# A change to a kernel

A Trainium2 kernel in raw Bass. Each change is traced through the code before it is run; then its result is given, and at the end why.

## The inputs

From the reference program:

~~~python
kernel_name = 'mk_decoder_preln_d1_seqx_r4_1f12a7'
~~~

The reference program's inputs, by name, type and shape:

~~~text
x: float32 [4, 1024, 256]
ctx_1024: float32 [4, 77, 256]
itok_BxS_1_4095: int32 [4, 1024]
L0_attn_in_proj_w: float32 [1024, 256]
L0_attn_conv_w: float32 [512, 1, 4]
L0_attn_x_proj_w: float32 [96, 512]
L0_attn_dt_proj_w: float32 [512, 64]
L0_attn_dt_proj_b: float32 [512]
L0_attn_A_log: float32 [512, 16]
L0_attn_D: float32 [512]
L0_attn_out_proj_w: float32 [256, 512]
L0_xattn_Wq: float32 [256, 256]
L0_xattn_bq: float32 [256]
L0_xattn_Wk: float32 [256, 256]
L0_xattn_bk: float32 [256]
L0_xattn_Wv: float32 [256, 256]
L0_xattn_bv: float32 [256]
L0_xattn_Wo: float32 [256, 256]
L0_xattn_bo: float32 [256]
L0_ffn_gate_w: float32 [8, 256]
L0_ffn_gate_up_w: float32 [8, 2048, 256]
L0_ffn_down_w: float32 [8, 256, 1024]
~~~

## The kernel

This version passes the check below. Parts that the changes do not touch are left out, as marked.

~~~python
import numpy as np
import concourse.bass as bass
from concourse import mybir
from collections import namedtuple
from contextlib import ExitStack
F32, BF16, I32, U32 = mybir.dt.float32, mybir.dt.bfloat16, mybir.dt.int32, mybir.dt.uint32
ACT = mybir.ActivationFunctionType
ALU = mybir.AluOpType
AXX = mybir.AxisListType.X
P = 128
BANK = 512
EPS = 1e-5
# ... lines 13 to 16 left out
STEPS = PAIRS + SINGLES
# ... lines 18 to 22 left out
STATE_MAP = [
# ... lines 24 to 27 left out
        ("m_ident", 128), ("m_wconv", 16), ("m_negA", 64), ("m_dvec", 8), ("m_xd_bias", 8), ("m_stats", 24),
        ("m_mv", 8), ("m_rstd", 8), ("m_nmean", 8), ("m_tail", 16), ("m_tail_sum", 16), ("m_tail_tmp", 16),
# ... lines 30 to 36 stand in the diff
        ("t_mv1", 8), ("t_mv2", 8), ("t_rstd1", 8), ("t_rstd2", 8), ("t_nmr2", 8), ("t_nmax", 16), ("t_total", 16), ("t_rtotal", 16),
        ("t_route", 56), ("t_rec", 128), ("t_lg", 32), ("t_cand", 32), ("t_where", 32), ("t_both", 32),
# ... lines 39 to 84 left out
MAP, ARENA = offsets()
ATTEND_AT = {(-1, 60): range(-16, -9), (0, 0): (-9,), (0, 6): (-8,), (0, 21): (-7,), (0, 22): (-6,), (0, 23): (-5,),
             (0, 24): (-4,), (0, 51): (-3,), (0, 53): (-2,), (0, 55): (-1,)}
Weights = namedtuple("Weights", "w1 w2 meta w1_loaded w2_loaded meta_loaded load_w1 load_w2 load_meta")
# ... lines 89 to 95 stand in the diff
    N = a_log.shape[1]
    R = dtproj_w.shape[0]
    KD = DM // P
    KE = ED // P
    CT = BANK
    TI = CT // P
    HALVES = T // CT
    NCH = NB * HALVES
    STEPS = N * KE
    TOTAL = NCH * STEPS
    ONE_ROW, C0, B0 = R, R + 32, R + 32 + N
    A_RING, BXT, HC = 6, 3, 4
# ... lines 108 to 111 left out
    G = 4
# ... lines 113 to 115 left out
    with ExitStack() as ctx:
        def sem(name):
            return ctx.enter_context(nc.semaphore(name))
# ... lines 119 to 151 left out
        ps = ctx.enter_context(nc.psum_tensor("m_ps", [P, 8, BANK], F32))
        parts = attention(sem, ident, ps)
        Y, BX, J = 0, 4, 6
        x_loaded, w_in_loaded, consts = sem("m_x_loaded"), sem("m_w_in_loaded"), sem("m_consts")
# ... lines 156 to 170 left out
        scan_done, hc_done, y_done, carried = sem("m_scan_done"), sem("m_hc_done"), sem("m_y_done"), sem("m_carried")
        d_done, gated = sem("m_d_done"), sem("m_gated")
# ... lines 173 to 179 stand in the diff
        RSTD_AT = 61
        APPLY_AT = 63
# ... lines 182 to 193 left out
        UT_AT = (43, 45, 46, 48)
        OUT_AT = (50, 55)
        XT_OUT_AT = (2, 2)
        YT_OUT_AT = (22, 23, 24, 25)
        XP_OUT_AT = 33
# ... lines 199 to 218 stand in the diff
                      "BT": (Y + 1,), "DT": (J, J + 1, BX, BX + 1), "UT": (Y, J, J + 1, Y + 1)}
        first_emptied = {kind: sem(f"m_first_{kind.lower()}") for kind in first_bank}
        def bank(kind, c, i=0):
            return ps[:, J + bank_of[kind][i] if c or kind not in first_bank else first_bank[kind][i], :]
        def wait_emptied(eng, kind, c, i=0):
            if c == 0 and kind in first_bank:
                eng.wait_ge(first_emptied[kind], i + 1)
            else:
                eng.wait_ge(emptied[bank_of[kind][i]], nth[kind, c, i] + 1)
        def empties(ins, kind, c, i=0):
            ins.then_inc(first_emptied[kind] if c == 0 and kind in first_bank else emptied[bank_of[kind][i]], 1)
        def rows_of_pool(row):
            return row // N * len(POOL_STATES) + sum(n < row % N for n in POOL_STATES)
        def wait_bxT(eng, row):
            eng.wait_ge(bxT_ready, TI * (row - rows_of_pool(row)))
            if rows_of_pool(row):
                eng.wait_ge(bxT_made, TI * rows_of_pool(row))
# ... lines 236 to 245 left out
        def _(sp):
# ... lines 247 to 250 left out
            for dst, src in [(wconv[:], conv_w.rearrange("(c p) k -> p c k", p=P)),
# ... lines 252 to 257 left out
                sp.dma_start(dst, src).then_inc(consts, 16)
            def c_rows(h):
                return c_rows_dram[(h + 1) // HALVES, :, ((h + 1) % HALVES) * CT:((h + 1) % HALVES + 1) * CT]
            def load_c(h, g):
                if h >= 0:
                    sp.wait_ge(hc_done, (STEPS * h + (g + 1) * G * KE) // 2)
                src = c_rows(h)[g * G:(g + 1) * G, :]
                sp.dma_start(c_bc[:, g * G:(g + 1) * G, :],
                             src.unsqueeze(0).to_broadcast([P, G, CT])).then_inc(cb_loaded[g], 16)
            for h in range(-1, NCH + 1):
# ... lines 268 to 271 left out
                if h == NCH - 1:
                    sp.wait_ge(z_done, TI * NCH)
                    sp.wait_ge(ut_done, KE * NCH)
                    sp.wait_ge(dt_done, KE * NCH)
                    sp.wait_ge(a_ready, STEPS * (NCH - 1))
                    wait_bxT(sp, N * (NCH - 1))
                    sp.wait_ge(x1_stored, 16 * 2)
                    parts.load_constants(sp)
                if has_e:
# ... lines 281 to 286 stand in the diff
                    sp.wait_ge(c_stored, 16 * (h + 2))
                    for g in range(NG - 1):
                        load_c(h, g)
                if has_e:
                    wait_emptied(sp, "OUT", h - 1, 1)
                    wait_emptied(sp, "OUT", h - 1, 0)
# ... lines 293 to 295 left out
            sp.wait_ge(x1_stored, 16 * NCH)
            parts.keep_chunks(sp)
        @block.gpsimd
        def _(pool):
# ... lines 300 to 305 left out
            def tail_sums(c):
# ... lines 307 to 312 left out
                for k in range(1, TAIL):
# ... lines 314 to 318 left out
                    p.tensor_tensor(tail_sum[:, :, 0:some], tail_sum[:, :, 0:some], tail_tmp[:, :, 0:some],
                                    ALU.add).then_inc(tail_step, 1)
            def scale_u(k):
                c, n, i = k // STEPS, k % STEPS // KE, k % KE
                row = k // KE
                if n not in POOL_STATES:
                    return
                if i == 0:
                    if n == POOL_STATES[0]:
                        wait_emptied(pool, "UT", c, KE - 1)
                        wait_emptied(pool, "UT", c, KE - 2)
                        wait_emptied(pool, "BT", c)
                    if row >= BXT:
                        pool.wait_ge(bx_done, KE * (row - BXT) + KE)
                p.tensor_tensor(bxT[:, row % BXT, i, :], uT[c % 2][:, i, :],
                                bT[:, c % 2, i, n:n + 1].to_broadcast([P, ED]), ALU.mult).then_inc(bxT_made, 1)
            def pair(k):
# ... lines 336 to 344 left out
                p.tensor_tensor(hc_ring[:, k % HC, :, :], h_ring[:, n % 2, e:e + 2, :],
                                c_bc[:, n, :].unsqueeze(1).to_broadcast([P, 2, CT]), ALU.mult).then_inc(hc_done, 1)
# ... lines 347 to 385 left out
        def _(act):
# ... lines 387 to 398 left out
            def scale_u(k):
                c, n, i = k // STEPS, k % STEPS // KE, k % KE
                row = k // KE
# ... lines 402 to 414 left out
            def softplus_ln(c, e):
                act.wait_ge(exp_done, KE * c + e + 1)
                a.activation(delta[c % 2][:, e, :], delta[c % 2][:, e, :], ACT.Ln, bias=1.0).then_inc(ln_done, 1)
# ... lines 418 to 430 left out
            def opening():
# ... lines 432 to 442 left out
                act.wait_ge(consts, N_CONST)
# ... lines 444 to 466 left out
            def slot(h, s, at, has_p, has_s, has_e):
                if h == -1 and s == 0:
                    opening()
                if 0 <= at + AHEAD < TOTAL:
                    a_step(at + AHEAD)
                if 0 <= at + AHEAD + KE < TOTAL:
                    scale_u(at + AHEAD + KE)
                c = h + 1
                if s == RSTD_AT and h != -1 and h + 2 < NCH:
                    root(h + 2)
                if has_p:
                    for i in range(KD):
# ... lines 479 to 484 stand in the diff
                            if i == 0 and h >= 2:
                                act.wait_ge(out_done, 2 * (h - 1))
                            emptying("YT", h - 1, i, yt_done, KE * (h - 1) + i + 1, ygT[:, i, :])
# ... lines 488 to 521 left out
        def _(dve):
            v = nc.vector
            def scan(k):
                c, n, e = k // STEPS, k % STEPS // KE, k % KE
                row = k // KE
                dve.wait_ge(a_ready, k + 1)
                dve.wait_ge(bx_done, k + 1)
                if k >= 2 * KE:
                    dve.wait_ge(hc_done, (k - 2 * KE) // 2 + 1)
# ... lines 531 to 536 left out
                v.tensor_tensor_scan(h_ring[:, n % 2, e, :], a_ring[:, k % A_RING, :], ps[:, BX + k % 2, :], initial,
                                     ALU.mult, ALU.add).then_inc(scan_done, 1)
            def keep_tail(c, e):
                v.tensor_copy(tail[:, e, :], bank("IN", c, e)[:, CT - TAIL:CT])
            def conv(c, e, k):
                done = TAIL * (KE * c + e) - KE if c else (TAIL - 1) * e - 1
                src, tap = bank("IN", c, e), TAIL - k
                if k == 0:
                    dve.wait_ge(in_done, KE * c + e + 1)
                    dve.wait_ge(d_done, KE * (c - 1) + e + 1)
# ... lines 547 to 554 left out
                ins = v.scalar_tensor_tensor(out=xc[:, e, k:CT], in0=src[:, 0:CT - k], scalar=wconv[:, e, tap:tap + 1],
# ... lines 556 to 573 left out
            def bound(c, e):
# ... lines 575 to 577 left out
                v.tensor_scalar(delta[c % 2][:, e, :], bank("DT", c, e), EXP_LIMIT, None, ALU.min).then_inc(bounded, 1)
            def delta_out(c, e):
                dve.wait_ge(ln_done, KE * c + e + 1)
                empties(v.tensor_tensor(delta[c % 2][:, e, :], bank("DT", c, e), delta[c % 2][:, e, :], ALU.max),
                        "DT", c, e)
# ... lines 583 to 585 left out
            def opening():
                dve.wait_ge(consts, N_CONST)
# ... lines 588 to 602 left out
            def slot(h, s, at, has_p, has_s, has_e):
# ... lines 604 to 616 left out
                if has_e and s in GATE_AT:
                    dve.wait_ge(y_done, STEPS * h)
                    dve.wait_ge(z_silu, h)
                    for i in (0, 1) if s == GATE_AT[0] else (2, 3):
                        z = zT[(h - 1) % 2][:, i, :]
                        v.tensor_tensor(z, ps[:, Y + i, :], z, ALU.mult).then_inc(gated, 1)
                if has_p:
# ... lines 624 to 632 left out
                    for e in range(KE):
                        if s == BOUND_AT[e]:
# ... lines 635 to 640 stand in the diff
                            dve.wait_ge(out_done, 2 * (h - 1) + i + 1)
                            dve.wait_ge(res_loaded, 16 * h)
                            r = x_res[:, 2 * i:2 * i + 2, :]
                            empties(v.tensor_tensor(r, bank("OUT", h - 1, i).rearrange("p (i d) -> p i d", d=DM), r,
                                                    ALU.add), "OUT", h - 1, i)
            slots(slot, parts.dve_program(dve))
        @block.tensor
        def _(pe):
            t = nc.tensor
            def begin(kind, c, i=0):
                if (kind, c, i) in nth and nth[kind, c, i]:
                    pe.wait_ge(emptied[bank_of[kind][i]], nth[kind, c, i])
                return bank(kind, c, i)
            def turned(out, src, done):
                for i in range(TI):
                    last = t.transpose(out[:, i * P:(i + 1) * P], src(i), ident[:])
                last.then_inc(done, 1)
            def bx(k):
                row, e = k // KE, k % KE
                if e == 0:
                    wait_bxT(pe, row + 1)
# ... lines 662 to 664 left out
            def y(k):
                c, n, e = k // STEPS, k % STEPS // KE, k % KE
                pe.wait_ge(hc_done, k // 2 + 1)
                for i in range(TI):
                    if n == 0 and e == 0 and c > 0:
                        pe.wait_ge(gated, TI * (c - 1) + i + 1)
                    last = t.matmul(ps[:, Y + i, e * P:(e + 1) * P], hc_ring[:, k // 2 % HC, e % 2, i * P:(i + 1) * P],
                                    ident[:], is_transpose=True, start=(n == 0 and e == 0), stop=(n == N - 1),
                                    skip_group_check=True)
                last.then_inc(y_done, 1)
            def d_term(c, e):
                if c == 0 and e == 0:
                    pe.wait_ge(diag_ready, KE)
                for i in range(TI):
                    last = t.matmul(ps[:, Y + i, e * P:(e + 1) * P], xc[:, e, i * P:(i + 1) * P], diag[:, e, :],
                                    start=False, stop=False, skip_group_check=True)
                last.then_inc(d_done, 1)
# ... lines 682 to 684 left out
            def project_x(c, e, k):
# ... lines 686 to 689 left out
                last = t.matmul(out, w_in[:, k, e * P:(e + 1) * P], xnT[:, k, :], start=(k == 0), stop=(k == KD - 1))
                if k == KD - 1:
                    last.then_inc(in_done, 1)
            def project_z(c, i, k):
                out = begin("Z", c, i) if k == 0 else bank("Z", c, i)
                last = t.matmul(out, xnT[:, k, i * P:(i + 1) * P], w_in[:, k, ED:2 * ED], start=(k == 0),
                                stop=(k == KD - 1))
                if k == KD - 1:
                    last.then_inc(z_done, 1)
            def project_xc(c, k):
                if c == 0 and k == 0:
                    pe.wait_ge(consts, N_CONST)
# ... lines 702 to 705 left out
                last = t.matmul(bank("XP", c), w_x[:, k, :], xc[:, k, :], start=(k == 0), stop=(k == KE - 1))
                if k == KE - 1:
                    last.then_inc(xp_done, 1)
# ... lines 709 to 717 left out
            def opening():
# ... lines 719 to 736 left out
                for e in range(KE):
                    if e == KE - 1:
                        wait_emptied(pe, "BT", 0)
                    turn_u(0, e)
            def slot(h, s, at, has_p, has_s, has_e):
# ... lines 742 to 760 left out
                if has_p:
                    for i in range(KD):
                        if s == XT_AT[i]:
                            turn_x(c, i)
                    for e in range(KE):
# ... lines 766 to 771 stand in the diff
                            if e == 0:
                                pe.wait_ge(gated, TI * h)
                            turned(begin("YT", h - 1, e), lambda j: zT[(h - 1) % 2][:, j, e * P:(e + 1) * P], yt_done)
# ... lines 775 to 789 left out
                if has_e:
                    for i in range(TI):
                        for k in range(KE):
                            if s == OUT_AT[i // 2] + 2 * (i % 2) + k // 2:
                                if i == 0 and k == 0:
                                    wait_emptied(pe, "YT", h - 1, KE - 1)
                                if i % 2 == 0 and k == 0:
                                    begin("OUT", h - 1, i // 2)
                                last = t.matmul(bank("OUT", h - 1, i // 2)[:, i % 2 * DM:(i % 2 + 1) * DM],
                                                ygT[:, k, i * P:(i + 1) * P], w_out[:, k, :], start=(k == 0),
                                                stop=(k == KE - 1))
                                if i % 2 == 1 and k == KE - 1:
                                    last.then_inc(out_done, 1)
            pe.wait_ge(w_in_loaded, 32)
            turn = parts.pe_program(pe)
            def attend(g):
                if g == ATTEND_AT[0, 6][0]:
                    pe.wait_ge(scan_done, TOTAL)
                if g == -1:
                    pe.wait_ge(gated, TI * NCH)
# ... lines 810 to 814 left out
def attention_parts(nc, place, weights, sem, ident, ps, experts, x1, ctx_t, pos, wq, wk, wv, wo, bq, bk, bv, bo, head_mask_c, v_mask_c,
                    inv_freq_c, gate_w, rank_c, route_c, rec_c, blank_c, steps_c, x2, xn2, spare, slots, tables):
    NBR, T, DM = x1.shape
    M = ctx_t.shape[1] // NBR
    NH, HD, E = 16, 16, gate_w.shape[1]
    HP = NH // 2
    KD = DM // P
    CH = BANK
    TI = CH // P
    NC = NBR * T // CH
    CB = T // CH
    HM = HP // 2 * M
# ... lines 827 to 834 stand in the diff
    C3 = TWO_PI - C1 - C2
    ROUND = 1.5 * 2 ** 23
    PI_IN = 3.1415925
    CAP = NBR * T
    NT = NC * TI
    HT = 2 * TI
    TOTAL = HT * NC
    HALVES = 2 * NC
    FIRST = -2 * HT
    P_RING, T_RING = 3, 3
    START, ANGLES = -HT, -HT - 3
# ... lines 846 to 849 left out
    xa = [place(f"t_xa{n}", [P, TI, DM]) for n in range(X_RING)]
    wq_sb, wk_sb, wv_sb, wo_sb = (place(f"t_{n}", [P, KD, DM]) for n in ("wq", "wk", "wv", "wo"))
# ... lines 852 to 858 stand in the diff
    ang, turns, sin_t, cos_t, tmp_t = (place(f"t_trig{i}", [P, NC * TI, HD // 2]) for i in range(5))
# ... lines 860 to 863 left out
    xn, xnT = place("t_xn", [P, TI, DM]), place("t_xnT", [P, KD, CH])
    q_in, q_rot = place("t_q", [P, TI, DM]), place("t_q_rot", [P, TI, DM])
    rope_a, rope_b = place("t_rope_a", [P, TI, NH, HD // 2]), place("t_rope_b", [P, TI, NH, HD // 2])
    qT, probs = place("t_qT", [P, 2, KD, CH]), place("t_probs", [P, P_RING, TI, HP * M])
    nmax, total, rtotal = (place(f"t_{n}", [P, 2, HP]) for n in ("nmax", "total", "rtotal"))
# ... lines 869 to 882 left out
    passed, hops = place("t_passed", [1, STEPS, E]), place("t_hops", [1, STEPS, E])
# ... lines 884 to 891 stand in the diff
    ln2, log2, rstd2_ready, xn2_ready = sem("t_ln2"), sem("t_log2"), sem("t_rstd2_ready"), sem("t_xn2_ready")
# ... lines 893 to 901 left out
    rk_done, rstep, placed, scattered = sem("t_rk_done"), sem("t_rstep"), sem("t_placed"), [sem("t_scattered0"), sem("t_scattered1")]
# ... lines 903 to 910 stand in the diff
                [("OUT", 1, -1), ("QT", 1, 1)]]
# ... lines 912 to 914 left out
    nth = {job: n for n, job in enumerate(job for g in range(FIRST, TOTAL) for job in jobs(g))}
    C5, C6, C7 = NC - 3, NC - 2, NC - 1
    nth["RK", C5, 0] = len(nth)
    def wait_emptied(eng, kind, c, i=0):
        eng.wait_ge(emptied, nth[kind, c, i] + 1)
# ... lines 920 to 927 left out
    def products(g):
        half, at = g // TI, g % TI
        found = [(half - 2, 3)] if at == 0 else [(half - 2, 4)] if at == 1 else \
            [(half - 1, 0), (half - 1, 1)] if at == 2 else [(half - 1, 2)]
# ... lines 932 to 938 stand in the diff
        return probs[:, g // TI % P_RING, g % TI, :].rearrange("p (h m) -> p h m", m=M)
    def scores_of(g):
        two = ps[:, S_BANK + 2 * (g % 2):S_BANK + 2 * (g % 2) + 2, 0:HM]
        return two.rearrange("p a (h m) -> p a h m", m=M)
    job_bank = ps[:, J_BANK, :]
    LATE = {("OUT", C7, 0): (0, 0), ("NT", C6, 0): (0, 1), ("LG", C6, 0): (0, 2), ("NT", C7, 0): (0, 3), ("LG", C7, 0): (0, 4),
            ("OUT", C7, 1): (1, 0), ("NT", C6, 1): (1, 1), ("NT", C7, 1): (1, 2), ("RK", C6, 0): (1, 3), ("RK", C7, 0): (1, 4)}
    LATE_IN_J = 1 + max(n for b, n in LATE.values() if b == 0)
    def late_bank(kind, c, i=0):
        return ps[:, (J_BANK, T_BANK + 1)[LATE[kind, c, i][0]], :]
    def wait_late(eng, kind, c, i=0):
        b, n = LATE[kind, c, i]
        eng.wait_ge(late[b], n + 1)
    def late_emptied(ins, kind, c, i=0):
# ... lines 953 to 955 left out
    ex = experts(ps, S_BANK, (O_BANK, J_BANK), (J_BANK, T_BANK), tabled, exp_done, o_evac, late[0], LATE_IN_J, tr_evac,
                 emptied, nth["RK", C5, 0], TOTAL, HALVES, UNITS, scattered, 2 * NT)
# ... lines 958 to 961 left out
    def load_constants(sp):
# ... lines 963 to 971 stand in the diff
                          (wq_sb[:], wq.rearrange("(c p) e -> p c e", p=P)),
                          (bq_bc[:], bq.unsqueeze(0).to_broadcast([P, DM])),
                          (wo_sb[:], wo.rearrange("(c p) e -> p c e", p=P)),
                          (gw_sb[:], gate_w.rearrange("(c p) e -> p c e", p=P)),
                          (bo_bc[:], bo.unsqueeze(0).to_broadcast([P, DM])),
                          (rank_w[:], rank_c), (route[:], route_c), (rec[:], rec_c), (steps[:], steps_c)])):
            for dst, src in pairs:
# ... lines 979 to 984 stand in the diff
        sp.wait_ge(zeroed, 1)
        for rows in spare:
            sp.dma_start(rows, zero_rows[:]).then_inc(blanked, 16)
        def keep_x2(c):
            if c < NC - 1:
                wait_emptied(sp, "OUT", c, 1)
            else:
                wait_late(sp, "OUT", c, 0)
                wait_late(sp, "OUT", c, 1)
# ... lines 994 to 1017 left out
        sp.wait_ge(s_done, TOTAL)
# ... lines 1019 to 1022 left out
        sp.wait_ge(pv_done, UNITS * HALVES)
# ... lines 1024 to 1038 left out
            weights.load_meta(sp, s)
        ex.sp(sp)
# ... lines 1041 to 1047 stand in the diff
        def mask_values(b):
            for u in range(UNITS):
                mask_value(b, u)
        def normalise(g):
            pool.wait_ge(recip_done, g + 1)
            tt(probs_of(g), probs_of(g), rtotal[:, g % 2, :].unsqueeze(2).to_broadcast([P, HP, M]),
               ALU.mult).then_inc(norm_done, 1)
        def half(t, n):
            return t[:].rearrange("p i (h d) -> p i h d", d=HD)[:, :, :, n * HD // 2:(n + 1) * HD // 2]
# ... lines 1057 to 1101 left out
        def slot(g):
# ... lines 1103 to 1105 left out
            if g == START:
                nc.gpsimd.memset(zero_rows[:], 0.0).then_inc(zeroed, 1)
                pool.wait_ge(consts, N_CONST)
# ... lines 1109 to 1116 left out
            if 0 <= c < NC and q == 1:
                pool.wait_ge(xn_ready, TI * c + TI)
                tt(xa[c % X_RING][:], xa[c % X_RING][:], bo_bc[:].unsqueeze(1).to_broadcast([P, TI, DM]),
                   ALU.add).then_inc(bo_added, 1)
# ... lines 1121 to 1133 left out
    def act_program(act):
# ... lines 1135 to 1145 left out
        def exps(g):
            act.wait_ge(max_done, g + 1)
            half = g // TI
            if half >= P_RING and g % TI == 0:
                act.wait_ge(tr_done, UNITS * (half - P_RING) + UNITS)
            src, dst = scores_of(g), probs_of(g)
            for h in range(HP):
                last = a.activation(dst[:, h, :], src[:, h // (HP // 2), h % (HP // 2), :], ACT.Exp,
                                    bias=nmax[:, g % 2, h:h + 1])
            last.then_inc(exp_done, 1)
        def turned(h, u):
            k, n = UNITS * h + u, ROWS[u]
# ... lines 1158 to 1160 left out
            a.activation(pT[0:n, k % T_RING, :], ps[0:n, T_BANK + k % 2, :], ACT.Copy).then_inc(tr_evac, 1)
        def head_out(h):
            act.wait_ge(pv_done, UNITS * h + UNITS)
# ... lines 1164 to 1175 stand in the diff
            a.activation(cos_t[:], tmp_t[:], ACT.Sin).then_inc(sin_done, 1)
            a.preload_act_table_set(EXP_LN)
# ... lines 1178 to 1224 left out
        def slot(g):
            if g == TOTAL:
# ... lines 1227 to 1233 stand in the diff
                exps(g)
            for h, u in units(g):
# ... lines 1236 to 1262 left out
    def dve_program(dve):
# ... lines 1264 to 1267 left out
        def angles():
            dve.wait_ge(angle_consts, N_ANGLE)
# ... lines 1270 to 1272 left out
            step(v.tensor_scalar(turns[:], ang[:], 1 / TWO_PI, ROUND, ALU.mult, ALU.add), 3)
            step(v.tensor_scalar(turns[:], turns[:], ROUND, None, ALU.subtract), 4)
            for n, part in enumerate((C1, C2, C3)):
                step(v.scalar_tensor_tensor(out=ang[:], in0=turns[:], scalar=-part, in1=ang[:],
                                            op0=ALU.mult, op1=ALU.add), 5 + n)
# ... lines 1278 to 1280 left out
            step(v.tensor_scalar(tmp_t[:], tmp_t[:], np.pi / 2, None, ALU.add), 10)
# ... lines 1282 to 1296 stand in the diff
            for i in range(TI):
# ... lines 1298 to 1300 left out
            v.tensor_scalar(rstd[:], mv[:, :, 1], EPS, None, ALU.add).then_inc(chain, 1)
# ... lines 1302 to 1368 left out
        def place(c):
            dve.wait_ge(rk_done, c + 1)
            v.tensor_tensor(base[:, c % 2, :], rank_bank(c)[:, E * TI:E * TI + E],
                            base[:, (c + 1) % 2, :] if c else index_cap, ALU.add)
            then(v.tensor_tensor(where[:], rank_bank(c)[:, 0:E * TI].rearrange("p (e i) -> p e i", e=E),
                                 over_i(base[:, (c + 1) % 2, :] if c else index_cap), ALU.add))
            then(v.tensor_tensor(at[:], one[:], where[:].unsqueeze(1).to_broadcast([P, 2, E, TI]), ALU.mult))
            if c <= C5:
                v.sem_inc(emptied, 1)
            else:
                v.sem_inc(late[LATE["RK", c, 0][0]], 1)
            then(v.reduce_sum(pos_f32[:], at[:].rearrange("p k e i -> p k i e"), AXX))
            if c >= 2:
                dve.wait_ge(scattered[c % 2], 16 * 2 * TI * (c // 2))
            v.tensor_copy(pos_u[:, c % 2, :, :], pos_f32[:]).then_inc(placed, 1)
# ... lines 1384 to 1466 left out
            late_emptied(v.tensor_tensor(x, late_bank("OUT", c, i).rearrange("p (i d) -> p i d", d=DM), x, ALU.add),
                         "OUT", c, i)
# ... lines 1469 to 1473 left out
        def drain():
# ... lines 1475 to 1483 left out
            wait_late(dve, "OUT", C7, 0)
            wait_late(dve, "OUT", C7, 1)
# ... lines 1486 to 1508 left out
        def slot(g):
# ... lines 1510 to 1514 left out
            if g == START:
                dve.wait_ge(consts, N_CONST)
# ... lines 1517 to 1524 left out
            for kind, k, i in jobs(g):
                if kind == "Q":
# ... lines 1527 to 1529 left out
                    v.tensor_tensor(q_in[:, 2 * i:2 * i + 2, :], job_bank.rearrange("p (i d) -> p i d", d=DM),
                                    bq_bc[:].unsqueeze(1).to_broadcast([P, 2, DM]), ALU.add).then_inc(emptied, 1)
                if kind == "OUT":
# ... lines 1533 to 1535 left out
                    v.tensor_tensor(x, job_bank.rearrange("p (i d) -> p i d", d=DM), x, ALU.add).then_inc(emptied, 1)
                if kind == "LG":
# ... lines 1538 to 1546 stand in the diff
                if q == 3:
                    dve.wait_ge(x_loaded, 16 * (c + 3))
# ... lines 1549 to 1557 left out
            if q == 7 and 0 <= c - 1 < NC:
                wait_emptied(dve, "OUT", c - 1, 1)
# ... lines 1560 to 1567 left out
            if q == 0 and 0 <= c - 2 < NC:
                shift(c - 2, nmr2, mv2, rstd2, rstd2_ready, nmr2_ready)
# ... lines 1570 to 1597 stand in the diff
            last.then_inc(done, 1)
        def projected(i, src, w, done, bank=job_bank):
            for n in range(2):
                tile = 2 * i + n
                for m in range(KD):
                    last = t.matmul(bank[:, n * DM:(n + 1) * DM], src(m)[:, tile * P:(tile + 1) * P],
                                    w[:, m, :], start=(m == 0), stop=(m == KD - 1))
            last.then_inc(done, 1)
        def logits(bank):
            for j in range(TI):
                for m in range(KD):
                    last = t.matmul(bank[:, j * E:(j + 1) * E], xn2T[:, m, j * P:(j + 1) * P], gw_sb[:, m, :],
                                    start=(m == 0), stop=(m == KD - 1))
            last.then_inc(lg_done, 1)
        def ranks(c):
            pe.wait_ge(chosen, c + 1)
            bank, flat = rank_bank(c), upto[:].rearrange("p e i -> p (e i)")
# ... lines 1615 to 1642 left out
        def scores(g):
# ... lines 1644 to 1648 left out
            for n in range(2):
                last = t.matmul(ps[:, S_BANK + 2 * (g % 2) + n, 0:HM], qT[:, c % 2, hf, i * P:(i + 1) * P],
                                k_blk[:, hf, c // CB, n * HM:(n + 1) * HM], start=True, stop=True)
            last.then_inc(s_done, 1)
        def turn(h, u):
# ... lines 1654 to 1658 left out
            for i in range(TI):
                last = t.transpose(ps[0:n, T_BANK + k % 2, i * P:(i + 1) * P],
                                   probs[:, h % P_RING, i, u * P:u * P + n], ident[:])
            last.then_inc(tr_done, 1)
        def times_v(h, u):
            k, n = UNITS * h + u, ROWS[u]
            b = h // 2 // CB
# ... lines 1666 to 1673 stand in the diff
                     start=(u == 0), stop=(u == UNITS - 1)).then_inc(pv_done, 1)
        steps_of = ex.pe(pe)
        def late_job(kind, c, i=0):
# ... lines 1677 to 1681 left out
            else:
                pe.wait_ge(tr_evac, UNITS * HALVES)
            bank = late_bank(kind, c, i)
# ... lines 1685 to 1736 left out
        def slot(g):
            if g == TOTAL:
                return drain()
            if g == -1:
                pe.wait_ge(k_blocks, KD * HP)
            if 0 <= g + 1 < TOTAL:
# ... lines 1743 to 1746 left out
            ahead = 1 if g < TOTAL else 0
            for kind, c, i in todo[:ahead]:
                job(kind, c, i)
            for h, u in products(g):
# ... lines 1751 to 1763 stand in the diff
    E, D, F2 = gate_up_w.shape
    KD, KF = D // P, F2 // 2 // P
    NSLOT = slots.shape[0]
# ... lines 1767 to 1781 left out
    def load_meta(sp, s):
        row = sp.value_load(tables[0:1, 1, s:s + 1], min_val=0, max_val=NSLOT - 2 * P)
# ... lines 1784 to 1787 left out
def experts_parts(nc, place, sem, ident, weights, xn2, tables, out, ps, gu_at, y_at, x_at, tabled, exp_done, o_evac, late_j,
# ... lines 1789 to 1791 left out
    _, E, KF, D = w2.shape
    F = KF * P
    KD = D // P
# ... lines 1795 to 1833 left out
    def pool_program(pool):
# ... lines 1835 to 1859 left out
    def act_program(act):
# ... lines 1861 to 1879 left out
    def dve_program(dve):
# ... lines 1881 to 1889 left out
        def down(s):
# ... lines 1891 to 1893 left out
            for i, tile in enumerate(tiles_of(s)):
                last = nc.vector.tensor_scalar(y[:, s % 2, i, :], y_bank(s)[:, i * D:(i + 1) * D],
# ... lines 1896 to 1905 left out
    def pe_program(pe):
        t = nc.tensor
        def turn_x(s):
# ... lines 1909 to 1916 left out
            for c in range(KD):
                for i in range(n):
                    last = t.transpose(x_bank(s)[:, (c * n + i) * P:(c * n + i + 1) * P],
                                       xg[:, s % X_RING, i, c * P:(c + 1) * P], ident[:])
            last.then_inc(x_turned, 1)
        def gate_up(s, g):
# ... lines 1923 to 1931 left out
            for f in range(n):
                for which in range(2):
                    lo = which * F + (g * n + f) * P
                    for c in range(KD):
                        last = t.matmul(gu_bank(s, g, which)[:, f * wide:(f + 1) * wide],
# ... lines 1937 to 1939 left out
        def down(s):
# ... lines 1941 to 1951 left out
            for i in range(len(tiles_of(s))):
                for f in range(KF):
                    last = t.matmul(y_bank(s)[:, i * D:(i + 1) * D], hT[:, s % 2, f, i * P:(i + 1) * P],
# ... lines 1955 to 1968 left out
def decoder_layer(nc, a, out):
    NB, T, DM = a["x"].shape
# ... lines 1971 to 1973 left out
    NT = NTOK // P
    c_rows = nc.dram_tensor("c_rows", (NB, N, T), F32).ap()
    x1 = nc.dram_tensor("x1", (NB, T, DM), F32).ap()
# ... lines 1977 to 1979 left out
    with ExitStack() as ctx:
        tables = ctx.enter_context(nc.sbuf_tensor("tables", [1, 3, STEPS], I32))
        start = -(-nc.sbuf_base // 32) * 32
        ctx.enter_context(nc.sbuf_tensor("arena", [P, ARENA], F32))
        def place(name, shape, dt=F32):
            return nc.alloc_sbuf_tensor_at(name, shape, dt, offset=start + 4 * MAP[name])
        def sem(name):
            return ctx.enter_context(nc.semaphore(name))
# ... lines 1988 to 1992 left out
            return attention_parts(nc, place, weights, sem, ident, ps, experts, x1, a["ctx_t"], a["pos"], a["wq"], a["wk"], a["wv"], a["wo"],
                                   a["bq"], a["bk"], a["bv"], a["bo"], a["head_mask"], a["v_mask"], a["inv_freq"],
                                   a["gate_w"], a["rank_w"], a["route"], a["rec"], a["blank"], a["steps"], x2,
                                   xn2[0:NTOK, :], (xn2[NTOK:NTOK + P, :], out[NTOK:NTOK + P, :]), slots, tables)
        mamba_phase(nc, place, ident, a["x"], a["in_w"], a["conv_w"], a["xproj_w"], a["dtproj_w"], a["dtproj_b"], a["a_log"],
                    a["d_vec"], a["out_w"], a["ident"], c_rows, x1, attention)
def kernel(**inputs):
# ... lines 2000 to 2002 left out
    B, T, D = i["x"].shape
    ED, _, KC = i["L0_attn_conv_w"].shape
    N = i["L0_attn_A_log"].shape[1]
    E = i["L0_ffn_gate_w"].shape[0]
    HD = 16
    NTOK = B * T
    NT = NTOK // P
# ... lines 2010 to 2012 left out
    M = i["ctx_1024"].shape[1]
    G = -(-(P // HD) * M // P)
    v_rows = (np.arange(G) * P + np.arange(P)[:, None]) // M
    arrays = dict(
# ... lines 2017 to 2020 left out
        ctx_t=i["ctx_1024"].reshape(-1, D).T, pos=i["itok_BxS_1_4095"].reshape(NT, P).T,
# ... lines 2022 to 2024 left out
        v_mask=(v_rows[:, :, None] == np.arange(P // HD)).astype(f32),
# ... lines 2026 to 2043 left out
~~~

## The check

Each version is built for the chip and then run in the instruction-level simulator with its race detector on. The run must end, and the outputs must be finite and agree with the reference within bounds. A version can fail by a data race, a semaphore race, a deadlock, NaN or inf, wrong values, a read of memory that it has not written, or a refusal by the build. The simulator fills memory that was never written with NaN and refuses most reads of bytes that still belong to an earlier tile.

## Change 1, to the kernel above

~~~diff
--- before.py
+++ after.py
@@ -30,7 +30,7 @@
         ("m_bT", 128), ("m_carry", 64),]
 ATTENTION_MAP = {
     "m_w_in": [
-        ("t_xa0", 1024), ("t_xa1", 1024), ("t_ctx_rep", 1848), ("t_wq", 512), ("t_wk", 512), ("t_wv", 512),
+        ("t_xa0", 1024), ("t_xa1", 1024), ("t_ctx", 616), ("t_v_rows", 1024), ("t_wq", 512), ("t_wk", 512), ("t_wv", 512),
         ("t_wo", 512), ("t_bq", 256), ("t_bv", 256), ("t_bo", 256), ("t_kT", 616), ("t_trig0", 256), ("t_trig1", 256),
         ("t_trig2", 256), ("t_trig3", 256), ("t_trig4", 256), ("t_gw", 16), ("t_bk", 8), ("t_mask", 8),
         ("t_inv_freq", 8), ("t_v_mask", 40), ("t_pos_i", 32), ("t_pos_f", 32), ("t_stats1", 24), ("t_stats2", 24),
@@ -89,7 +89,7 @@
 Experts = namedtuple("Experts", "sp pool act dve pe")
 Steps = namedtuple("Steps", "turn_x gate_up down rest")
 PoolSteps = namedtuple("PoolSteps", "gather scatter rest")
-Parts = namedtuple("Parts", "load_constants keep_chunks pool_program act_program dve_program pe_program first last")
+Parts = namedtuple("Parts", "load_constants spread_values fill fill_out_act fill_out_dve keep_chunks pool_program act_program dve_program pe_program first last")
 def mamba_phase(nc, place, ident, x, in_w, conv_w, xproj_w, dtproj_w, dtproj_b, a_log, d_vec, out_w, ident_c, c_rows_dram, x1, attention):
     NB, T, DM = x.shape
     ED, KC = conv_w.shape
@@ -173,7 +173,7 @@
         N_CONST = 16 * 9
         LN = 2 * TI + 2
         bank_of = {"XT": (0, 1), "IN": (0, 1, 0, 1), "YT": (0, 0, 0, 0), "Z": (1, 0, 1, 0), "XP": (1,),
-                   "BT": (0,), "DT": (1, 0, 1, 0), "UT": (1, 0, 1, 0), "OUT": (1, 0)}
+                   "BT": (0,), "DT": (1, 0, 1, 0), "UT": (1, 0, 1, 0), "OUT": (1, 0), "KV": (0, 1, 0, 1)}
         LN_AT = (52, 52, 53, 54)
         AGGR_AT = 60
         EPS_AT = 60
@@ -199,20 +199,22 @@
         BT_OUT_AT = 34
         UT_OUT_AT = (44, 45, 47, 49)
         Z_OUT_AT = (27, 28, 61, 63)
+        KV_AT = (28, 32, 36, 40)
+        KV_OUT_AT = (30, 34, 39, 43)
         OUT_OUT_AT = (54, 59)
         BOUND_AT = (35, 36, 40, 41)
         DT_OUT_AT = (38, 39, 43, 44)
         EXP_AT = (36, 37, 41, 42)
         LN1_AT = (37, 38, 42, 43)
         fill_at = {"XT": XT_AT, "IN": IN_AT, "YT": YT_AT, "Z": Z_AT, "XP": (XP_AT,), "BT": (BT_AT,), "DT": DT_AT,
-                   "UT": UT_AT, "OUT": OUT_AT}
+                   "UT": UT_AT, "OUT": OUT_AT, "KV": KV_AT}
         order = sorted(((kind, i) for kind, at in fill_at.items() for i in range(len(at))),
                        key=lambda f: fill_at[f[0]][f[1]])
         nth, fills = {}, [0, 0]
         for h in range(0, NCH + 1):
             for kind, i in order:
-                c = h - 1 if kind in ("YT", "OUT") else h + 1
-                if 0 <= c < NCH:
+                c = h - 1 if kind in ("YT", "OUT") else h if kind == "KV" else h + 1
+                if 0 <= c < NCH and (kind != "KV" or h == NCH - 1):
                     nth[kind, c, i] = fills[bank_of[kind][i]]
                     fills[bank_of[kind][i]] += 1
         first_bank = {"XT": (J, J + 1), "IN": (Y, Y + 1, Y + 2, Y + 3), "Z": (J, J + 1, Y + 2, Y + 3), "XP": (Y,),
@@ -281,6 +283,12 @@
                     if h - 1 > 0:
                         sp.wait_ge(x1_stored, 16 * (h - 1))
                     sp.dma_start(x_res[:], xv[h - 1]).then_inc(res_loaded, 16)
+                if h == NCH:
+                    sp.wait_ge(hc_done, TOTAL // 2)
+                    sp.wait_ge(d_done, KE * NCH)
+                    wait_emptied(sp, "KV", NCH - 1, 2)
+                    wait_emptied(sp, "KV", NCH - 1, 3)
+                    parts.spread_values(sp)
                 if has_p:
                     wait_emptied(sp, "XP", h + 1)
                     sp.dma_start(c_rows(h), xd_rows[C0:C0 + N, :]).then_inc(c_stored, 16)
@@ -479,6 +487,10 @@
                         if s == XT_OUT_AT[i]:
                             act.wait_ge(z_done, TI * c)
                             emptying("XT", c, i, xt_done, KD * c + i + 1, xnT[:, i, :])
+                if h == NCH - 1:
+                    for i in range(2):
+                        if s == KV_OUT_AT[i]:
+                            empties(parts.fill_out_act(act, i, bank("KV", h, i)), "KV", h, i)
                 if has_e:
                     for i in range(KE):
                         if s == YT_OUT_AT[i]:
@@ -635,6 +647,11 @@
                             bound(c, e)
                         if s == DT_OUT_AT[e]:
                             delta_out(c, e)
+                if h == NCH - 1:
+                    for i in range(2, 4):
+                        if s == KV_OUT_AT[i]:
+                            wait_emptied(dve, "KV", h, i - 2)
+                            empties(parts.fill_out_dve(dve, i, bank("KV", h, i)), "KV", h, i)
                 if has_e:
                     for i in range(2):
                         if s == OUT_OUT_AT[i]:
@@ -766,6 +783,10 @@
                         for k in range(KD):
                             if s == IN_AT[e] + k:
                                 project_x(c, e, k)
+                if h == NCH - 1:
+                    for i in range(4):
+                        if s == KV_AT[i]:
+                            parts.fill(pe, i, begin("KV", h, i))
                 if has_e:
                     for e in range(KE):
                         if s == YT_AT[e]:
@@ -827,8 +848,6 @@
     SCALE = HD ** -0.5
     UNITS = v_mask_c.shape[1]
     ROWS = [min(P, HP * M - g * P) for g in range(UNITS)]
-    REP = 3
-    assert (UNITS - 1) * P % M + P <= REP * M and M - 1 + P <= REP * M
     TWO_PI = 2 * np.pi
     C1 = 6.28125
     C2 = float(np.float32(np.floor((TWO_PI - C1) * 2 ** 20) / 2 ** 20))
@@ -852,7 +871,8 @@
     bq_bc, bv_bc, bo_bc = (place(f"t_{n}", [P, DM]) for n in ("bq", "bv", "bo"))
     gw_sb, bk_col = place("t_gw", [P, KD, E]), place("t_bk", [P, KD])
     mask, inv_freq = place("t_mask", [P, HP]), place("t_inv_freq", [P, HD // 2])
-    kT, ctx_rep = place("t_kT", [P, KD, NBR * M]), place("t_ctx_rep", [P, KD, NBR, REP * M])
+    v_rows = place("t_v_rows", [P, NBR, DM])
+    kT, ctx = place("t_kT", [P, KD, NBR * M]), place("t_ctx", [P, KD, NBR * M])
     k_blk, v_all = place("t_k_blk", [P, KD, NBR, HP * M]), place("t_v_all", [P, NBR, UNITS, DM])
     v_mask = place("t_v_mask", [P, UNITS, HP])
     pos_i, pos_f = place("t_pos_i", [P, NC * TI], I32), place("t_pos_f", [P, NC * TI])
@@ -884,8 +904,9 @@
     eid, first = place("t_eid", [1, STEPS]), place("t_first", [1, STEPS])
     S_BANK, J_BANK, O_BANK, T_BANK = 0, 4, 5, 6
     angle_consts, k_consts, consts = sem("t_angle_consts"), sem("t_k_consts"), sem("t_consts")
-    k_done, k_evac, k_blocks = sem("t_k_done"), sem("t_k_evac"), sem("t_k_blocks")
-    v_done, v_evac, v_masked = sem("t_v_done"), sem("t_v_evac"), sem("t_v_masked")
+    k_done, k_blocks = sem("t_k_done"), sem("t_k_blocks")
+    v_done, v_masked = sem("t_v_done"), sem("t_v_masked")
+    v_spread = [sem("t_v_spread0"), sem("t_v_spread1")]
     trig_step, sin_done = sem("t_trig_step"), sem("t_sin_done")
     x_loaded = sem("t_x_loaded")
     ln1, log1, rstd1_ready, xn_ready = sem("t_ln1"), sem("t_log1"), sem("t_rstd1_ready"), sem("t_xn_ready")
@@ -903,8 +924,14 @@
     late, rec_ready = [sem("t_late_j"), sem("t_late_t")], sem("t_rec_ready")
     blanked, zeroed, tabled = sem("t_blanked"), sem("t_zeroed"), sem("t_tabled")
     x2_stored, xn2_kept = sem("t_x2_stored"), sem("t_xn2_kept")
-    V_FILLS = NBR * UNITS // 2
-    N_ANGLE, N_K, N_CONST = 16 * 2, 16 * (3 + REP * KD), 16 * 12
+    runs = []
+    for u in range(UNITS):
+        filled = 0
+        while filled < ROWS[u]:
+            row = (u * P + filled) % M
+            runs.append((u, filled, row, min(M - row, ROWS[u] - filled)))
+            filled += runs[-1][-1]
+    N_ANGLE, N_K, N_CONST = 16 * 2, 16 * (3 + KD), 16 * 12
     LN, ROPE = 2 * TI + 1, 6
     jobs_at = [[("XT", 0, 1), ("XT", 1, 1)], [("Q", 0, 1)], [("Q", 1, 1), ("NT", 0, -2)],
                 [("NT", 1, -2), ("RK", 0, -3)], [("LG", 0, -2)], [], [("OUT", 0, -1), ("QT", 0, 1)],
@@ -932,7 +959,6 @@
         return [(h, u) for h, u in found if 0 <= h < HALVES]
     MASK_AT = (2, 2, 6, 6, 7)
     LIST_AT = [PLACE_AT + (EARLY_CHUNKS - 1) * HT + n for n in (1, 2, 3, 4)]
-    VALUES_AT = [START + n for n in range(V_FILLS)]
     def step_of(g):
         return g // HT, g // TI % 2, g % TI
     def probs_of(g):
@@ -963,9 +989,7 @@
         load_x(sp, 0)
         for loaded, pairs in (
                 (angle_consts, [(pos_i[:], pos), (inv_freq[:], inv_freq_c)]),
-                (k_consts, [(ctx_rep[:, c, :, r * M:(r + 1) * M],
-                             ctx_t[c * P:(c + 1) * P, :].rearrange("p (b m) -> p b m", m=M))
-                            for c in range(KD) for r in range(REP)] +
+                (k_consts, [(ctx[:, c, :], ctx_t[c * P:(c + 1) * P, :]) for c in range(KD)] +
                  [(wk_sb[:], wk.rearrange("(c p) e -> p c e", p=P)), (bk_col[:], bk), (mask[:], head_mask_c)]),
                 (consts, [(wv_sb[:], wv.rearrange("(c p) e -> p c e", p=P)),
                           (bv_bc[:], bv.unsqueeze(0).to_broadcast([P, DM])), (v_mask[:], v_mask_c),
@@ -979,6 +1003,37 @@
                 sp.dma_start(dst, src).then_inc(loaded, 16)
         sp.dma_start(slots.rearrange("(p j) d -> p (j d)", p=P), blank_c).then_inc(blanked, 16)
         load_x(sp, 1)
+    def spread_values(sp):
+        for n, batches in enumerate((slice(0, 1), slice(1, NBR))):
+            for u, to, row, count in runs:
+                sp.dma_start(v_all[to:to + count, batches, u, :], v_rows[row:row + count, batches, :]).then_inc(v_spread[n], 16)
+    def fill(pe, i, bank):
+        t = nc.tensor
+        if i < KD:
+            pe.wait_ge(k_consts, N_K)
+            for n in range(KD):
+                last = t.matmul(bank[:, 0:NBR * M], wk_sb[:, n, i * P:(i + 1) * P], ctx[:, n, :],
+                                start=(n == 0), stop=(n == KD - 1))
+            last.then_inc(k_done, 1)
+        else:
+            pe.wait_ge(consts, N_CONST)
+            for j in range(2):
+                b = 2 * (i - KD) + j
+                for n in range(KD):
+                    last = t.matmul(bank[0:M, j * DM:(j + 1) * DM], ctx[:, n, b * M:(b + 1) * M], wv_sb[:, n, :],
+                                    start=(n == 0), stop=(n == KD - 1))
+            last.then_inc(v_done, 1)
+    def fill_out_act(act, c, bank):
+        act.wait_ge(k_consts, N_K)
+        act.wait_ge(k_done, c + 1)
+        return nc.scalar.activation(kT[:, c, :], bank[:, 0:NBR * M], ACT.Identity, bias=bk_col[:, c:c + 1])
+    def fill_out_dve(dve, i, bank):
+        j = i - KD
+        dve.wait_ge(consts, N_CONST)
+        dve.wait_ge(v_done, j + 1)
+        return nc.vector.tensor_tensor(v_rows[0:M, 2 * j:2 * j + 2, :],
+                                       bank[0:M, :].rearrange("p (i d) -> p i d", d=DM),
+                                       bv_bc[0:M, :].unsqueeze(1).to_broadcast([M, 2, DM]), ALU.add)
     def keep_chunks(sp):
         for c in range(2, X_RING):
             load_x(sp, c)
@@ -1041,7 +1096,7 @@
     def pool_program(pool):
         tt = nc.gpsimd.tensor_tensor
         def mask_value(b, u):
-            pool.wait_ge(v_evac, (b * UNITS + u) // 2 + 1)
+            pool.wait_ge(v_spread[1 if b else 0], 16 * len(runs))
             v = v_all[:, b, u, :].rearrange("p (a h d) -> p a h d", a=2, d=HD)
             tt(v, v, v_mask[:, u, :].unsqueeze(1).unsqueeze(3).to_broadcast([P, 2, HP, HD]),
                ALU.mult).then_inc(v_masked, 1)
@@ -1164,12 +1219,7 @@
             if h >= 4 and h % 2 == 0:
                 act.wait_ge(out_done, 2 * (h // 2 - 1))
             a.activation(oT[:, h // 2 % 2, h % 2, :], ps[:, O_BANK, :], ACT.Copy).then_inc(o_evac, 1)
-        def keys_and_angles():
-            act.wait_ge(k_consts, N_K)
-            for c in range(KD):
-                act.wait_ge(k_done, c + 1)
-                a.activation(kT[:, c, :], ps[:, O_BANK, 0:NBR * M], ACT.Identity,
-                             bias=bk_col[:, c:c + 1]).then_inc(k_evac, 1)
+        def angle_tables():
             act.wait_ge(trig_step, 8)
             a.activation(sin_t[:], ang[:], ACT.Sin).then_inc(sin_done, 1)
             act.wait_ge(trig_step, 10)
@@ -1227,7 +1277,7 @@
                 return drain()
             c, q = g // HT, g % HT
             if g == START + 1:
-                keys_and_angles()
+                angle_tables()
             if g % TI == 2 and 0 <= g // TI - 2 < HALVES:
                 head_out(g // TI - 2)
             if 0 <= g < TOTAL:
@@ -1282,15 +1332,9 @@
         def key_blocks():
             dve.wait_ge(k_consts, N_K)
             for c in range(KD):
-                dve.wait_ge(k_evac, c + 1)
                 for h in range(HP):
                     v.tensor_scalar(k_blk[:, c, :, h * M:(h + 1) * M], kT[:, c, :].rearrange("p (b m) -> p b m", m=M),
                                     mask[:, h:h + 1], None, ALU.mult).then_inc(k_blocks, 1)
-        def values(f):
-            dve.wait_ge(v_done, f + 1)
-            v.tensor_tensor(v_all[:].rearrange("p b g d -> p (b g) d")[:, 2 * f:2 * f + 2, :],
-                            ps[:, O_BANK, :].rearrange("p (i d) -> p i d", d=DM),
-                            bv_bc[:].unsqueeze(1).to_broadcast([P, 2, DM]), ALU.add).then_inc(v_evac, 1)
         def measure(c, i, st, chain):
             v.bn_stats(st[:, i, :], xa[c % X_RING][:, i, :]).then_inc(chain, 1)
         def spread(c, st, mv, rstd, chain):
@@ -1538,9 +1582,6 @@
                     dve.wait_ge(lg_done, k + 1)
                     v.tensor_copy(lg[:].rearrange("p e i -> p i e"),
                                   job_bank[:, 0:TI * E].rearrange("p (i e) -> p i e", e=E)).then_inc(emptied, 1)
-            for f in range(V_FILLS):
-                if g == VALUES_AT[f]:
-                    values(f)
             if g in LIST_AT:
                 list_early(LIST_AT.index(g))
             if 0 <= c + 2 < NC:
@@ -1570,28 +1611,6 @@
         return slot
     def pe_program(pe):
         t = nc.tensor
-        def keys():
-            pe.wait_ge(k_consts, N_K)
-            for c in range(KD):
-                if c:
-                    pe.wait_ge(k_evac, c)
-                for n in range(KD):
-                    last = t.matmul(ps[:, O_BANK, 0:NBR * M], wk_sb[:, n, c * P:(c + 1) * P], ctx_rep[:, n, :, 0:M],
-                                    start=(n == 0), stop=(n == KD - 1))
-                last.then_inc(k_done, 1)
-        def values(f):
-            if f == 0:
-                pe.wait_ge(k_evac, KD)
-                pe.wait_ge(consts, N_CONST)
-            else:
-                pe.wait_ge(v_evac, f)
-            for i in range(2):
-                b, u = (2 * f + i) // UNITS, (2 * f + i) % UNITS
-                for n in range(KD):
-                    last = t.matmul(ps[:, O_BANK, i * DM:(i + 1) * DM],
-                                    ctx_rep[:, n, b, u * P % M:u * P % M + P], wv_sb[:, n, :],
-                                    start=(n == 0), stop=(n == KD - 1))
-            last.then_inc(v_done, 1)
         def turned(src, done, bank=job_bank):
             for i in range(TI):
                 last = t.transpose(bank[:, i * P:(i + 1) * P], src(i), ident[:])
@@ -1666,8 +1685,6 @@
             pe.wait_ge(tr_evac, k + 1)
             if u == 0:
                 pe.wait_ge(v_masked, UNITS * b + UNITS)
-                if h == 0:
-                    pe.wait_ge(v_evac, V_FILLS)
                 if h:
                     pe.wait_ge(o_evac, h)
             t.matmul(ps[:, O_BANK, :], v_all[0:n, b, u, h % 2 * P:(h % 2 + 1) * P], pT[0:n, k % T_RING, :],
@@ -1751,13 +1768,8 @@
                 times_v(h, u)
             for kind, c, i in todo[ahead:]:
                 job(kind, c, i)
-            if g == START:
-                keys()
-            for f in range(V_FILLS):
-                if g == VALUES_AT[f]:
-                    values(f)
         return slot
-    return Parts(load_constants, keep_chunks, pool_program, act_program, dve_program, pe_program, FIRST, TOTAL + 1)
+    return Parts(load_constants, spread_values, fill, fill_out_act, fill_out_dve, keep_chunks, pool_program, act_program, dve_program, pe_program, FIRST, TOTAL + 1)
 def tiles_of(s):
     return (2 * s, 2 * s + 1) if s < PAIRS else (PAIRS + s,)
 def expert_weights(place, sem, tables, slots, gate_up_w, down_w):
~~~

### Trace

1. Hunks in order.
- Map: `t_ctx_rep` 1848 becomes `t_ctx` 616 plus `t_v_rows` 1024, so later entries move 208 words down.
- `Parts` gains four fields.
- Banks: kind "KV" joins `bank_of`, `fill_at` and `nth`, with fill slots 28/32/36/40 and empty slots 30/34/39/43.
- SP: `spread_values` at h == NCH.
- ACT empties KV 0, 1; DVE empties KV 2, 3; PE fills all four.
- Attention: the REP assertion goes; `ctx` and `v_rows` tiles appear; `k_evac` and `v_evac` are dropped, `v_spread[0..1]` is added; `runs` and `N_K` are computed.
- `load_constants` loads `ctx` once per c.
- `mask_value` waits on `v_spread`. `keys`, `values` and their waits go from ACT, DVE and PE. `Parts(...)` returns the new functions.

2. Shapes. `t_ctx_rep` = KD·NBR·3·M = 1848 with KD = 2 gives NBR·M = 308, so NBR = 4 and M = 77. `ctx` is 2·308 = 616 and `v_rows` 4·256 = 1024; both match the map. The total shrinks by 208 words, so space closes. `v_mask` 40 gives UNITS = 5, and ROWS = 128 four times, then 616 − 512 = 104. `Parts` has 12 fields and 12 values in the same order.

3. Constant counts. `k_consts` receives two `ctx` loads, `wk_sb`, `bk_col` and `mask`: 5·16, and `N_K` = 16·(3 + 2). The `consts` list has twelve pairs, matching 16·12.

4. Rotation of banks 6 and 7. At h = NCH−1 only YT, KV and OUT have a legal c. Order on bank 6: YT 0–3, KV 0, KV 2, OUT 1. On bank 7: KV 1, KV 3, OUT 0. `if 0 <= c < NCH and (kind != "KV" or h == NCH - 1)` counts KV once. KV 0 fills at 28 after the last YT evacuation at 25; KV 2 fills at 36 after KV 0 is emptied at 30; OUT at 50 and 55 follows the empties at 39 and 43. `begin` waits for the preceding count. Can increments from ACT and DVE on one `emptied` meet a wait out of order? PE cannot write KV 2 before KV 0 is emptied, and DVE additionally runs `wait_emptied(dve, "KV", h, i - 2)`. The chain is serial. Since h is not 0, `first_emptied` is never selected.

5. Matmuls. Keys: `wk_sb[:, n, i*P:(i+1)*P]` is 128×128 and `ctx[:, n, :]` is 128×308, giving 308 columns in one bank. Values: lhsT is `ctx[:, n, b*M:(b+1)*M]`, 77 columns, and the output is `bank[0:M, j*DM:(j+1)*DM]`. Two groups share the bank; does the second start spoil the first? Group j = 0 has ended before j = 1 starts, and the Trainium skill's PSUM page says the first matmul's flag clears bits and not data. Only rows 0–76 are read, all written. For i = 2, b is 0, 1; for i = 3, b is 2, 3; DVE writes `v_rows[0:M, 2*j:2*j+2, :]` with j = 0, 1, the same batches. DVE reads one PSUM tensor and one SBUF tensor, which is legal.

6. Operand readiness. PE waits `k_consts` for i < 2 and `consts` for i ≥ 2. ACT waits `k_consts` (covers `bk_col`) and `k_done`; DVE waits `consts` (covers `bv_bc`) and `v_done`. Can PE at slot 28 hang on SP? SP issues the constants in `if h == NCH - 1`, after waits on `z_done`, `ut_done`, `dt_done`, `a_ready` and bxT for finished work, and x1 chunks 0 and 1. The OUT waits of that trip, met at 54 and 59, come after it. The `zeroed` wait stands in `keep_chunks`, after the loop. No cycle shows.

7. The removed `dve.wait_ge(k_evac, c + 1)` in `key_blocks`. Who orders ACT's `kT` write before DVE's read? `empties(parts.fill_out_act(...))` attaches the `emptied` increment to that activation. DVE waits for KV 0 at slot 39 and KV 1 at slot 43 of h = NCH−1. `key_blocks` stands in the attention program; no attention slot is printed before (-1, 60), so both halves of `kT` are covered by those waits.

8. What else did `k_evac` carry? It placed DVE's `k_blk` writes after PE's `scan_done` wait and PE's earlier reads, if `k_blk` lies over Mamba state. DVE's own gate waits `y_done` at `STEPS * h`, which at h = NCH covers every y matmul and so every `hc_ring` read. YT evacuations start at slot 22 and need the gates first. The `key_blocks` call line is left out, but ACT's old producer ran at g = −7, slot 21 of h = NCH, so a consumer sensibly sits there or later.

9. The removed `v_evac` wait in `times_v`. Its bank O_BANK = 5 no longer carries value fills. Bank 5's last Mamba use is bx, closed by `pe.wait_ge(scan_done, TOTAL)` at g = −8. `v_masked >= UNITS*b + UNITS` still precedes the v_all read.

10. `runs`. u0: (0,0,77),(77,0,51). u1: 26 from row 51, 77, 25. u2: 52 from row 25, 76. u3: 1 from row 76, 77, 50. u4: 27 from row 50, 77, total 104. That is 12 runs, each DMA adds 16, and `16 * len(runs)` = 192 is the full sum per semaphore. Destination row u·128+p takes source row (u·128+p) mod 77, the head-major arrangement of `k_blk`. Batch 0 uses `v_spread[0]`, batches 1–3 `v_spread[1]`, as `v_spread[1 if b else 0]` selects. Partial sums cannot satisfy the wait because it is the total.

11. Source of the spread. SP waits KV 2 and KV 3 emptied, which are the DVE writes of `v_rows`. Destination: `hc_done >= TOTAL // 2` implies all scans and all reads of `h_ring` and `c_bc`; `d_done >= KE * NCH` implies the last reads of `xc` and `diag`. It does not cover PE's last reads of `hc_ring`. Which state lies under `v_all` is left out, so no overlap can be shown.
The pool reaches its masking after its last pairs if these end before the attention slots; nothing printed makes a cycle.

12. Unwritten rows. `mask_value` reads `v_all[:, b, u, :]` on 128 partitions, but for u = 4 the spread writes only 0–103. Do rows 104–127 hold NaN? Addresses come from one arena shared with earlier state. The SP waits point to `c_bc` ([P, 16, 512]) or `xc`, which were written on all partitions, making the bytes finite and old. `times_v` reads `v_all[0:n...]` with n = 104 for u = 4, so they never reach a result. The pool's touch of them follows the same ordered waits. It fails only if some stripe lies on bytes never written; the map is left out.

13. Early writes over old state. `v_rows` occupies words 2664–3688 of its region, formerly `ctx_rep`, loaded at the same point. `kT` moves to 6504–7120 and is written about one chunk earlier than before. Its neighbours, `bo` below and `gw` above, are DMA targets from `load_constants`, after its retiring waits; ACT waits `k_consts`, which orders it after those same waits. The state under it is left out, and nothing printed shows a live reader.

14. Weighing. Counts, banks, shapes and the lost `k_evac` order all close. The riskiest new access is the full-height masking read of step 12, closed for results by `v_all[0:n, ...]`; the overlays in steps 11 and 13 remain as residual risk. The forecast is a pass.

Verdict before the run: it passes the check (chance of passing: 72 in 100).

### Result

The version read memory that it had not written, or went out of bounds.

~~~text
RuntimeError: Attempt to read data for sbuf tensor t_v_all_112 (id: 71) accessed memory that's potentially conflicting with
  - m_h_ring_88 (line 1997, 
~~~

## Trying a fix

Step 12 names the access: `mask_value` reads all 128 partitions of `t_v_all` for unit 4, whose `runs` write only 0–103. The message shows partitions 104–127 likely still belong to `m_h_ring`; it is cut there. Masking must stop at `ROWS[u]`, as `times_v` does; no result needs the rest.

~~~diff
--- before.py
+++ after.py
@@ -1098,6 +1098,7 @@
         def mask_value(b, u):
             pool.wait_ge(v_spread[1 if b else 0], 16 * len(runs))
-            v = v_all[:, b, u, :].rearrange("p (a h d) -> p a h d", a=2, d=HD)
-            tt(v, v, v_mask[:, u, :].unsqueeze(1).unsqueeze(3).to_broadcast([P, 2, HP, HD]),
+            n = ROWS[u]
+            v = v_all[0:n, b, u, :].rearrange("p (a h d) -> p a h d", a=2, d=HD)
+            tt(v, v, v_mask[0:n, u, :].unsqueeze(1).unsqueeze(3).to_broadcast([n, 2, HP, HD]),
                ALU.mult).then_inc(v_masked, 1)
         def mask_values(b):
~~~

Each masking instruction now reads exactly the rows that the spread DMAs wrote: 128 for units 0–3 and 104 for unit 4. `times_v` reads the same rows. Counts, waits and space stay as they were. The remaining risk is a second fault that this read hid, such as a spread landing on state with a live reader, for example `hc_ring`, which the printed waits of SP do not fully cover. A pass is likely. Chance of passing: 84 in 100.

The patched version passed the check.

The pass confirms that stopping `mask_value` at `ROWS[u]` removes the refused read; the patched version was not run on a chip. It cures the fault with no added wait and gives up nothing of the change. Which stripe of the older tile lies under partitions 104 to 127 stays an inference from a left-out map. The race feared over `hc_ring` did not show in this run. No other printed access to `v_all` needs mending.

## Why change 1 failed

The rule comes from the statement of the check: most reads of bytes that still belong to an earlier tile are refused, whatever values they hold.

Before the change the DVE's `values` wrote every unit of `v_all` on all partitions, from 128-column slices of `ctx_rep`. That full-height write protected the Pool's full-height masking.

On a chip (not run), likely only the checker objects. The instruction multiplies old bytes in place, and `times_v` reads `v_all[0:n, b, u, ...]` and `pT[0:n, ...]`, so the extra rows reach no product.

The trace in hindsight. Step 12 reached the exact place and went wrong in closing it. It saw that the masking reads more rows than the spread writes, and then asked whether the old bytes were finite and whether they reached a result. It concluded "It fails only if some stripe lies on bytes never written". The check has a second clause, on bytes of an earlier tile, under which old state fails just as NaN would, whichever tile it is. The step's guess at `c_bc` or `xc` as the owner also does not fit the reported access; the message names `m_h_ring`, whose reads step 11 had listed as retired by `hc_done`. Such a wait orders the accesses but does not make the bytes part of `v_all`; only a write does.

Step 14 then called this read "closed for results by `v_all[0:n, ...]`". That closes the values, not the read. The removed `values` block was never compared with `runs` as a writer. The patched version passed with the masking cut to the written rows and nothing else altered, so the overlays that steps 11 and 13 left open caused no failure in that run. A smaller slip, with no part in the failure: step 13 calls `gw` the neighbour above `kT`, but the map puts `t_trig0` to `t_trig4` between them.

To carry over. When a write of a tile over reused memory is replaced by one that fills only part of it, check that every later read of the tile, those of in-place operations included, stays within the bytes that some write of the tile has covered. Most reads of finite leftovers still fail a checker that tracks which tile owns the bytes.
